# A change to a kernel

A Trainium2 kernel in Tile for eight cores. Each change is traced through the code before it is run; then its result is given, and at the end why.

## The inputs

From the reference program:

~~~python
kernel_name = 'mk_seq_preln_d2_jaxref_r8_b7c2e4'
~~~

The reference program's inputs, by name, type and shape, before any split over the cores:

~~~text
L0_attn_x: bfloat16 [8, 1024, 128]
L0_attn_Wq: bfloat16 [256, 128]
L0_attn_Wkv_down: bfloat16 [64, 128]
L0_attn_Wk_up: bfloat16 [256, 64]
L0_attn_Wv_up: bfloat16 [256, 64]
L0_attn_Wo: bfloat16 [128, 256]
L0_ffn_gate_w: bfloat16 [14, 128]
L0_ffn_w1: bfloat16 [14, 128, 256]
L0_ffn_b1: bfloat16 [14, 256]
L0_ffn_w2: bfloat16 [14, 256, 128]
L0_ffn_b2: bfloat16 [14, 128]
L1_attn_Wq: bfloat16 [128, 128]
L1_attn_Wk: bfloat16 [128, 128]
L1_attn_Wv: bfloat16 [128, 128]
L1_attn_Wo: bfloat16 [128, 128]
L1_ffn_router_w: bfloat16 [8, 128]
L1_ffn_W1: bfloat16 [8, 128, 512]
L1_ffn_b1: bfloat16 [8, 512]
L1_ffn_W2: bfloat16 [8, 512, 128]
L1_ffn_b2: bfloat16 [8, 128]
~~~

## The kernel

This version passes the check below.

~~~python
import math
from concourse import mybir, bass
import concourse.tile as tile
F32 = mybir.dt.float32
BF = mybir.dt.bfloat16
U32 = mybir.dt.uint32
I32 = mybir.dt.int32
F16 = mybir.dt.float16
AF = mybir.ActivationFunctionType
ALU = mybir.AluOpType
AX = mybir.AxisListType
ET = mybir.EngineType
SIZES = (2, 2, 2, 1, 1)
NG = len(SIZES)
TM = max(SIZES)
GM = 128 * TM
MAIN = (("A", 0), ("A", 1), ("M", 0), ("A", 2), ("M", 1), ("A", 3), ("A", 4), ("M", 2), ("M", 3), ("M", 4))
CAP = 1280
FLAG_CAP = CAP
FLAG_OK = 65536
CSH = 0.5
def input_shard_spec():
    return {"L0_attn_x": (("core_a", "core_b", "hbm"), None, None)}
class K:
    pass
def kernel(tc, ins, outs):
    nc = tc.nc
    with (
        tc.tile_pool(name="wt", bufs=1) as wt,
        tc.tile_pool(name="sb", bufs=2) as sb,
        tc.tile_pool(name="big", bufs=3, space=bass.MemoryType.PSUM) as pbig,
        tc.tile_pool(name="pod", bufs=1, space=bass.MemoryType.PSUM) as pod,
        tc.tile_pool(name="pacc", bufs=1, space=bass.MemoryType.PSUM) as pacc,
        tc.tile_pool(name="pmisc", bufs=3, space=bass.MemoryType.PSUM) as pmisc,
        tc.tile_pool(name="dr", bufs=2, space=bass.MemoryType.DRAM) as dr,
    ):
        body(tc, nc, ins, outs, wt, sb, pbig, pod, pacc, pmisc, dr)
class Pace:
    def __init__(self):
        self.free = dict(a=0.0, p=0.0, d=0.0)
        self.live = []
    def add(self, gen, at=None, bias=0.0, overlap=False):
        e = K()
        e.gen, e.bias, e.overlap = gen, bias, overlap
        e.ready = self.now() if at is None else at
        self.live.append(e)
        return e
    def now(self):
        return self.free["a"]
    def step(self):
        e = min(self.live, key=lambda x: x.ready - x.bias)
        c = next(e.gen, None)
        if c is None:
            self.live.remove(e)
            return e
        act, pe, dve, lat = c
        t = e.ready
        start = t
        for r, d in (("p", pe), ("d", dve), ("a", act)):
            if d:
                start = max(t, self.free[r])
                self.free[r] = t = start + d
        e.ready = start if e.overlap else t + 0.35 + lat
        return e
def drain(*secs):
    live = list(secs)
    while live:
        live = [s for s in live if next(s, None) is not None]
def chain(*gens):
    for g in gens:
        yield from g
def body(tc, nc, ins, outs, wt, sb, pbig, pod, pacc, pmisc, dr):
    V, S, G, T, Y = nc.vector, nc.scalar, nc.gpsimd, nc.tensor, nc.sync
    def misc(shape=None, dt=F32):
        t = pmisc.tile([128, 512], F32, name="misc", tag="misc")
        return t if dt == F32 else t[:].bitcast(dt)
    x_bf = wt.tile([128, 8, 128], BF, name="x_bf")
    xin = ins["L0_attn_x"][0].rearrange("(t p) d -> p t d", p=128)
    for i in range(2):
        Y.dma_start(out=x_bf[:, 4 * i:4 * i + 4], in_=xin[:, 4 * i:4 * i + 4])
    def load(name, shape, src, q, pool=None, tag=None):
        t = (pool or wt).tile(shape, BF, name=name, **({"tag": tag} if tag else {}))
        q.dma_start(out=t[:], in_=src)
        return t
    wkd_n = load("wkd_n", [64, 128], ins["L0_attn_Wkv_down"][:, :], S)
    wku_n = load("wku_n", [128, 2, 64], ins["L0_attn_Wk_up"].rearrange("(c m) r -> m c r", m=128), S)
    wq_n = load("wq_n", [128, 2, 128], ins["L0_attn_Wq"].rearrange("(c m) d -> m c d", m=128), S)
    wvu_n = load("wvu_n", [128, 2, 64], ins["L0_attn_Wv_up"].rearrange("(c m) r -> m c r", m=128), S)
    idf = wt.tile([128, 128], F32, name="idf")
    idb = wt.tile([128, 128], BF, name="idb")
    G.memset(idf[:], 0.0)
    G.affine_select(out=idf[:], in_=idf[:], compare_op=ALU.not_equal, fill=1.0, base=0,
                    pattern=[[-1, 128]], channel_multiplier=1)
    V.tensor_copy(idb[:], idf[:])
    mhalf = wt.tile([128, 8], F32, name="mhalf")
    G.memset(mhalf[:], -0.5)
    def ln(x, n, outp, eps=1e-5):
        st = sb.tile([128, 8, 6], F32, name="stt", tag="st")
        mv = sb.tile([128, 8, 2], F32, name="mv", tag="mv")
        rs = sb.tile([128, 8], F32, name="rs", tag="rs")
        for t in range(n):
            V.bn_stats(st[:, t], x[:, t])
        for t in range(n):
            V.bn_aggr(mv[:, t], st[:, t])
        V.tensor_scalar(rs[:, :n], mv[:, :n, 1], eps, None, ALU.add)
        G.tensor_tensor(rs[:, :n], rs[:, :n], mhalf[:, :n], ALU.pow)
        for t in range(n):
            V.tensor_scalar(outp[:, t], x[:, t], mv[:, t, 0:1], rs[:, t:t + 1], ALU.subtract, ALU.mult)
    def transposed(name, srcs, kp, dst_shape, dt=BF, copy=V.tensor_copy):
        p = misc([128, 512], BF)
        off = 0
        for s_ in srcs:
            r = s_.shape[0]
            T.transpose(p[:kp, off:off + r], s_, idb[:r, :r])
            off += r
        d = wt.tile(dst_shape, dt, name=name)
        copy(d[:], p[:kp, :off])
        return d
    xn = sb.tile([128, 8, 128], BF, name="xn", tag="D", bufs=1)
    xnT = sb.tile([128, 1024], BF, name="xnT", tag="C", bufs=1)
    qT = wt.tile([128, 2, 1024], BF, name="qT")
    kT = wt.tile([128, 2, 1024], BF, name="kT")
    latT = sb.tile([64, 1024], BF, name="latT", tag="at")
    v33 = wt.tile([128, 8, 8, 33], BF, name="v33")
    rall = wt.tile([128, 8, 8], F32, name="rall")
    qms = [wt.tile([128, 8, GM], BF, name="qm%d" % i) for i in range(2)]
    G.memset(qms[0][:], 0.0)
    def qmask(g, eng):
        s = st[g]
        s.qm = qms[g % 2]
        for j in range(4):
            r = slice(32 * j, 32 * j + 32)
            eng.tensor_copy(s.qm[r].rearrange("p (c j) n -> p c j n", c=2)[:, :, j, :s.n], qT[r, :, s.q0:s.q0 + s.n])
    st = []
    for g in range(NG):
        s = K()
        s.g, s.tg, s.t0 = g, SIZES[g], sum(SIZES[:g])
        s.n, s.q0, s.tail, s.late = 128 * s.tg, 128 * s.t0, g >= 2, g >= 3
        s.posted = s.lin_state = s.lin_done = s.routed = False
        s.x3 = wt.tile([128, s.tg, 128], F32, name="x3_%d" % g)
        s.n3b = wt.tile([128, s.tg, 128], BF, name="n3b_%d" % g)
        s.lg = wt.tile([128, s.tg, 8], F32, name="lg8_%d" % g)
        s.oh1 = wt.tile([128, s.tg, 8], BF, name="oh1_%d" % g)
        s.ob = wt.tile([128, s.tg, 128], BF, name="ob%d" % g)
        s.ev = wt.tile([128, 8, s.n], BF, name="ev%d" % g)
        st.append(s)
    for hf in range(2):
        ln(x_bf[:, 4 * hf:4 * hf + 4], 4, xn[:, 4 * hf:4 * hf + 4])
        if hf == 0:
            wkdT = transposed("wkdT", [wkd_n[:]], 128, [128, 64], copy=S.copy)
            wkuT = transposed("wkuT", [wku_n[:, 0], wku_n[:, 1]], 64, [64, 256], copy=S.copy)
            wqT = transposed("wqT", [wq_n[:, 0], wq_n[:, 1]], 128, [128, 256], copy=S.copy)
            wvuT = transposed("wvuT", [wvu_n[:, 0], wvu_n[:, 1]], 64, [64, 256], copy=S.copy)
    G.memset(v33[:, :, :, 32:33], 1.0)
    G.memset(qms[1][:], 0.0)
    for hf in range(2):
        cs = slice(512 * hf, 512 * hf + 512)
        p = misc([128, 512], BF)
        for t in range(4):
            T.transpose(p[:, t * 128:(t + 1) * 128], xn[:, 4 * hf + t], idb[:])
        V.tensor_copy(xnT[:, cs], p[:, :512])
        p = misc([128, 512])
        T.matmul(p[:64, :], wkdT[:], xnT[:, cs], start=True, stop=True)
        S.copy(latT[:, cs], p[:64, :])
        for c in range(2):
            p = misc([128, 512])
            T.matmul(p[:], wqT[:, c * 128:(c + 1) * 128], xnT[:, cs], start=True, stop=True)
            S.copy(qT[:, c, cs], p[:])
            p = misc([128, 512])
            T.matmul(p[:], wkuT[:, c * 128:(c + 1) * 128], latT[:, cs], start=True, stop=True)
            V.tensor_copy(kT[:, c, cs], p[:])
        if hf == 0:
            qmask(0, V)
    def vproj(tp):
        p = misc([128, 512])
        for u in range(2):
            t = 2 * tp + u
            T.matmul(p[:, u * 256:(u + 1) * 256], latT[:, t * 128:(t + 1) * 128], wvuT[:], start=True, stop=True)
        V.tensor_copy(v33[:, 2 * tp:2 * tp + 2, :, :32], p[:].rearrange("p (u h m) -> p u h m", u=2, m=32))
    w1_n = wt.tile([128, 14, 256], BF, name="w1_n")
    V.tensor_copy(w1_n[0:1, 0, 0:1], xn[0:1, 0, 0:1])
    Y.dma_start(out=w1_n[:], in_=ins["L0_ffn_w1"].rearrange("e d f -> d e f"))
    b1_n = sb.tile([128, 4096], BF, name="b1_n", tag="wb0")
    G.memset(b1_n[:], 0.0)
    Y.dma_start(out=b1_n[0:1, :3584], in_=ins["L0_ffn_b1"].rearrange("e f -> (e f)").unsqueeze(0))
    wo_n = load("wo_n", [128, 256], ins["L0_attn_Wo"][:, :], Y)
    gw_n = load("gw_n", [14, 128], ins["L0_ffn_gate_w"][:, :], Y)
    w2_n = load("w2_n", [128, 14, 2, 128], ins["L0_ffn_w2"].rearrange("e (c f) d -> f e c d", f=128), Y)
    b2_n = load("b2_n", [14, 128], ins["L0_ffn_b2"][:, :], Y)
    lw_n = {}
    for nm in ("Wq", "Wk", "Wv", "Wo"):
        lw_n[nm] = load("l" + nm, [128, 128], ins["L1_attn_" + nm][:, :], Y)
    rw_n = load("rw_n", [8, 128], ins["L1_ffn_router_w"][:, :], Y)
    W1_n = load("W1_n", [128, 8, 512], ins["L1_ffn_W1"].rearrange("e d f -> d e f"), Y)
    B1_n = sb.tile([128, 4096], BF, name="B1_n", tag="wb0")
    G.memset(B1_n[:], 0.0)
    Y.dma_start(out=B1_n[0:1, :], in_=ins["L1_ffn_b1"].rearrange("e f -> (e f)").unsqueeze(0))
    W2_n = load("W2_n", [128, 8, 4, 128], ins["L1_ffn_W2"].rearrange("e (c f) d -> f e c d", f=128), Y)
    B2_n = load("B2_n", [8, 128], ins["L1_ffn_b2"][:, :], Y)
    B2z = wt.tile([128, 1024], BF, name="B2z")
    G.memset(B2z[:], 0.0)
    Y.dma_start(out=B2z[0:1, :], in_=ins["L1_ffn_b2"].rearrange("e d -> (e d)").unsqueeze(0))
    tri = wt.tile([128, 128], BF, name="tri")
    G.memset(tri[:], 1.0)
    G.affine_select(out=tri[:], in_=tri[:], compare_op=ALU.is_ge, fill=0.0, base=0,
                    pattern=[[1, 128]], channel_multiplier=-1)
    negc = wt.tile([128, 128], BF, name="negc")
    G.memset(negc[:], -1.0 / 128.0)
    posc = wt.tile([128, 128], BF, name="posc")
    G.memset(posc[:], 1.0 / (128.0 * CSH))
    mone = wt.tile([128, 8], F32, name="mone")
    G.memset(mone[:], -1.0)
    ebase = wt.tile([128, 32], F32, name="ebase")
    G.memset(ebase[:], math.e)
    iota = wt.tile([128, 16], F32, name="iota")
    G.iota(iota[:], pattern=[[1, 16]], base=0, channel_multiplier=0, allow_small_or_imprecise_dtypes=True)
    bd9 = wt.tile([128, 16, 9], F32, name="bd9")
    G.memset(bd9[:], 1.0)
    G.affine_select(out=bd9[:], in_=bd9[:], compare_op=ALU.is_ge, fill=0.0, base=0,
                    pattern=[[-8, 16], [0, 9]], channel_multiplier=1)
    G.affine_select(out=bd9[:], in_=bd9[:], compare_op=ALU.is_ge, fill=0.0, base=7,
                    pattern=[[8, 16], [0, 9]], channel_multiplier=-1)
    rvar = wt.tile([128, 4], F32, name="rvar")
    V.tensor_reduce(rvar[:], bd9[:, :, 0].rearrange("p (r j) -> p j r", j=4), AX.X, ALU.add)
    io_f = sb.tile([128, 1024], F32, name="io_f", tag="at")
    G.iota(io_f[:], pattern=[[1, 1024]], base=0, channel_multiplier=0, allow_small_or_imprecise_dtypes=True)
    slots = wt.tile([128, 1024], F16, name="slots")
    G.tensor_copy(slots[:], io_f[:])
    iop = wt.tile([128, 8], F32, name="iop")
    G.iota(iop[:], pattern=[[128, 8]], base=0, channel_multiplier=1, allow_small_or_imprecise_dtypes=True)
    ioe = wt.tile([128, 8], F32, name="ioe")
    G.iota(ioe[:], pattern=[[128, 8]], base=0, channel_multiplier=0, allow_small_or_imprecise_dtypes=True)
    tris = wt.tile([128, 128], BF, name="tris")
    G.memset(tris[:], 1.0)
    G.affine_select(out=tris[:], in_=tris[:], compare_op=ALU.is_gt, fill=0.0, base=0,
                    pattern=[[1, 128]], channel_multiplier=-1)
    ones = wt.tile([128, 128], BF, name="ones")
    G.memset(ones[:], 1.0)
    lstate0 = wt.tile([128, 16, 9], F32, name="lstate")
    lst = [lstate0]
    G.memset(lstate0[:], 0.0)
    W = K()
    def late_weights():
        for tp in range(1, 4):
            vproj(tp)
            yield (0, .5, .6, 0)
        W.woT = transposed("woT", [wo_n[:, 0:128], wo_n[:, 128:256]], 128, [128, 256])
        yield (0, .25, .35, 0)
        W.gT = transposed("gT", [gw_n[:]], 128, [128, 14], F32)
        yield (0, .25, .35, 0)
        W.w1 = w1_n
        yield from absorb(w1_n, b1_n, 3584)
    def late_weights2():
        W.lqT = transposed("lqT", [lw_n["Wq"][:]], 128, [128, 128])
        W.lkT = transposed("lkT", [lw_n["Wk"][:]], 128, [128, 128])
        yield (0, .25, .35, 0)
        W.lkvT = transposed("lkvT", [lw_n["Wk"][:], lw_n["Wv"][:]], 128, [128, 256])
        yield (0, .25, .35, 0)
        W.loT = transposed("loT", [lw_n["Wo"][:]], 128, [128, 128])
        W.rT = transposed("rT", [rw_n[:]], 128, [128, 8], F32)
        yield (0, .25, .35, 0)
        W.W1 = W1_n
        yield from absorb(W1_n, B1_n, 4096)
    def absorb(src, brow, ne):
        sf = src[:].rearrange("p e f -> p (e f)")
        for o in range(0, ne, 512):
            p = misc([128, 512])
            T.matmul(p[:], negc[:], sf[:, o:o + 512], start=True, stop=False)
            T.matmul(p[:], posc[:], brow[:, o:o + 512], start=False, stop=True)
            V.tensor_tensor(sf[:, o:o + 512], sf[:, o:o + 512], p[:], ALU.add)
            yield (0, .55, .6, 0)
    scale = 32 ** -0.5
    def wide(s):
        return pbig.tile([128, 512], F32, name="wide", tag="big") if s.late else misc()
    def ecopy(s, out, in_):
        (S.copy if s.tail else V.tensor_copy)(out, in_)
    def attention(g):
        s = st[g]
        tg, n = s.tg, s.n
        s.an = sb.tile([128, TM, 8, 32], BF, name="an", tag="an")
        S.preload_act_table_set("exp_and_others")
        hs = 8 // tg
        hh_ = hs // 2
        state = K()
        def pv(c, kt, hf, P):
            if kt == 0 and hf == 0:
                state.od = pod.tile([128, 8, 33], F32, name="od", tag="od")
            od = state.od[:].rearrange("p (t h) m -> p t h m", t=tg)
            for u in range(hh_):
                h = hf * hh_ + u
                for t in range(tg):
                    T.matmul(od[:, t, h], P[:, u, t * 128:(t + 1) * 128], v33[:, kt, hs * c + h],
                             start=(kt == 0 and h == 0 and t == 0), stop=kt == 7, skip_group_check=True)
            if kt == 7 and hf == 1:
                r = rall[:, (s.t0 + c) if tg == 2 else s.t0].rearrange("p (t h) -> p t h", t=tg)
                V.reciprocal(r, od[:, :, :, 32])
                V.tensor_tensor(s.an[:, :tg, hs * c:hs * c + hs], od[:, :, :, :32],
                                r.unsqueeze(3).to_broadcast([128, tg, hs, 32]), ALU.mult)
        q = []
        for c in range(tg):
            for kt in range(8):
                for hf in range(2):
                    sp = pbig.tile([128, hh_, n], F32, name="sp", tag="big")
                    h0 = hs * c + hf * hh_
                    T.matmul(sp[:], kT[:, h0 // 4, kt * 128:(kt + 1) * 128], s.qm[:, h0:h0 + hh_, :n], start=True, stop=True)
                    P = sb.tile([128, hh_, n], BF, name="P", tag="P", bufs=6)
                    S.activation(P[:], sp[:], AF.Exp, scale=scale)
                    q.append((c, kt, hf, P))
                    if len(q) > 3:
                        pv(*q.pop(0))
                    yield (.49, .36, .03, 0)
                if c == tg - 1 and kt == 1 and g + 1 < NG:
                    qmask(g + 1, G)
        for a in q:
            pv(*a)
    def routing(lg, n):
        mx = sb.tile([128, TM, 8], F32, name="mx", tag="mx")
        ix = sb.tile([128, TM, 8], U32, name="ix", tag="ix")
        for t in range(n):
            V.max(mx[:, t], lg[:, t])
        for t in range(n):
            V.max_index(ix[:, t], mx[:, t], lg[:, t])
        return mx, ix
    def logits(s, n, gT, E, res, lg=None):
        tg = s.tg
        p = misc()
        for t in range(tg):
            T.transpose(p[:, t * 128:(t + 1) * 128], n[:, t], idf[:])
        nT = sb.tile([128, GM], F32, name="nT", tag="nT")
        ecopy(s, nT[:, :s.n], p[:, :s.n])
        res.nT = nT
        yield (0, .15 * tg, .17 * tg, 0)
        p = misc()
        for t in range(tg):
            T.matmul(p[:, t * E:(t + 1) * E], nT[:, t * 128:(t + 1) * 128], gT[:], start=True, stop=True)
        if lg is None:
            lg = sb.tile([128, TM, E], F32, name="lg", tag="lg%d" % E)
        V.tensor_copy(lg[:, :tg], p[:, :tg * E].rearrange("p (t e) -> p t e", e=E))
        res.lg = lg
        yield (0, .05, .1, 0)
    def post(g):
        s = st[g]
        tg, n = s.tg, s.n
        p = misc(dt=BF)
        for t in range(tg):
            for c in range(2):
                T.transpose(p[:, (c * tg + t) * 128:(c * tg + t + 1) * 128],
                            s.an[:, t, 4 * c:4 * c + 4].rearrange("p h m -> p (h m)"), idb[:])
        aT = sb.tile([128, 2, GM], BF, name="aT", tag="aT")
        V.tensor_copy(aT[:, :, :n], p[:, :2 * n].rearrange("p (c n) -> p c n", c=2))
        yield (0, .15 * tg, .2 * tg, 0)
        p = misc()
        for t in range(tg):
            for c in range(2):
                T.matmul(p[:, t * 128:(t + 1) * 128], aT[:, c, t * 128:(t + 1) * 128],
                         W.woT[:, c * 128:(c + 1) * 128], start=c == 0, stop=c == 1)
        s.x1 = sb.tile([128, TM, 128], F32, name="x1", tag="x1", bufs=3)
        V.tensor_tensor(s.x1[:, :tg], p[:, :n].rearrange("p (t d) -> p t d", d=128), x_bf[:, s.t0:s.t0 + tg], ALU.add)
        yield (0, .15 * tg, .2 * tg, 0)
        s.n1 = sb.tile([128, TM, 128], F32, name="nrm", tag="nrm", bufs=4)
        ln(s.x1, tg, s.n1)
        yield (0, 0, .55 * tg + .1, 1.0)
        r = K()
        yield from logits(s, s.n1, W.gT, 14, r)
        s.n1c = sb.tile([128, GM], BF, name="nTc", tag="nTc", bufs=3)
        V.tensor_scalar(s.n1c[:, :n], r.nT[:, :n], CSH, None, ALU.add)
        mx, ix = routing(r.lg, tg)
        ex = sb.tile([128, TM, 15], F32, name="ex", tag="ex")
        exx = ex[:, :tg]
        V.tensor_tensor(exx[:, :, :14], r.lg[:, :tg], mx[:, :tg, 0:1].to_broadcast([128, tg, 14]), ALU.subtract)
        V.tensor_tensor(exx[:, :, 14:15], mx[:, :tg, 1:2], mx[:, :tg, 0:1], ALU.subtract)
        S.activation(exx, exx, AF.Tanh, scale=0.5)
        oh = sb.tile([128, 2, TM, 14], F32, name="oh", tag="oh")
        for k in range(2):
            V.tensor_tensor(oh[:, k, :tg], iota[:, None, :14].to_broadcast([128, tg, 14]),
                            ix[:, :tg, k:k + 1].to_broadcast([128, tg, 14]), ALU.is_equal)
        yield (.1, 0, .15 * tg + .4, 0)
        z = sb.tile([128, TM, 4], F32, name="z", tag="z")
        zz = z[:, :tg]
        dn = sb.tile([128, TM, 15], F32, name="dn", tag="dn")
        V.tensor_scalar(dn[:, :tg], exx, -1.0, 1.0, ALU.mult, ALU.add)
        V.reciprocal(dn[:, :tg], dn[:, :tg])
        V.scalar_tensor_tensor(exx, exx, 1.0, dn[:, :tg], ALU.add, ALU.mult)
        yield (0, 0, .6, 0)
        V.tensor_reduce(zz[:, :, 1], exx[:, :, :14], AX.X, ALU.add)
        V.tensor_scalar(zz[:, :, 2:3], exx[:, :, 14:15], 1.0, None, ALU.add)
        V.scalar_tensor_tensor(zz[:, :, 2:3], zz[:, :, 1:2], 1e-10, zz[:, :, 2:3], ALU.mult, ALU.max)
        V.reciprocal(zz[:, :, 2], zz[:, :, 2])
        V.tensor_tensor(zz[:, :, 3:4], zz[:, :, 2:3], exx[:, :, 14:15], ALU.mult)
        for k in range(2):
            V.tensor_tensor(oh[:, k, :tg], oh[:, k, :tg], zz[:, :, 2 + k:3 + k].to_broadcast([128, tg, 14]), ALU.mult)
        ws = sb.tile([128, TM, 14], BF, name="ws", tag="ws")
        V.tensor_tensor(ws[:, :tg], oh[:, 0, :tg], oh[:, 1, :tg], ALU.add)
        yield (0, 0, .8, .2)
        p = misc(dt=BF)
        for t in range(tg):
            T.transpose(p[:14, t * 128:(t + 1) * 128], ws[:, t], idb[:])
        s.wT = sb.tile([14, GM], BF, name="wT", tag="wT", bufs=3)
        V.tensor_copy(s.wT[:, :n], p[:14, :n])
        d = dr.tile([14, n], BF, name="dw", tag="dw%d" % g)
        Y.dma_start(out=d[:], in_=s.wT[:, :n])
        wb = sb.tile([128, 16 * GM], BF, name="wb", tag="wb0")
        s.posted = True
        s.wb = wb[:, :14 * n].rearrange("p (e n) -> p e n", n=n)
        Y.dma_start(out=wb[:, :14 * n], in_=d[:].rearrange("e n -> (e n)").partition_broadcast(128))
        yield (0, .1, .2, 0)
    def moe0(g):
        s = st[g]
        tg, n = s.tg, s.n
        acc = pod.tile([128, 512], F32, name="acc", tag="od")
        for t in range(tg):
            T.matmul(acc[:, t * 128:(t + 1) * 128], s.wT[:, t * 128:(t + 1) * 128], b2_n[:],
                     start=t == 0, stop=False, skip_group_check=True)
        def second(e0, ne, hw):
            for e in range(ne):
                for c in range(2):
                    for t in range(tg):
                        T.matmul(acc[:, t * 128:(t + 1) * 128], hw[:, e, c, t * 128:(t + 1) * 128],
                                 w2_n[:, e0 + e, c], start=False, stop=(e0 + e == 13 and c == 1),
                                 skip_group_check=True)
        q = []
        ne = 2 // tg
        for i, e0 in enumerate(range(0, 14, ne)):
            hp = pbig.tile([128, ne, 2, n], F32, name="hp", tag="big")
            for e in range(ne):
                for c in range(2):
                    T.matmul(hp[:, e, c], W.w1[:, e0 + e, c * 128:(c + 1) * 128], s.n1c[:, :n], start=True, stop=True)
            hh = sb.tile([128, ne, 2, n], BF, name="hh", tag="hh", bufs=5)
            S.activation(hh[:], hp[:], AF.Gelu)
            hw = sb.tile([128, ne, 2, n], BF, name="hw", tag="hw", bufs=5)
            V.tensor_tensor(
                hw[:], hh[:], s.wb[:, e0:e0 + ne].unsqueeze(2).to_broadcast([128, ne, 2, n]), ALU.mult)
            q.append((e0, ne, hw))
            if len(q) > 3:
                second(*q.pop(0))
            yield (.49, .6, .25, 0)
        for a in q:
            second(*a)
        t1 = sb.tile([128, TM, 128], F32, name="t1", tag="t1")
        tt = t1[:, :tg]
        V.tensor_tensor(tt, acc[:, :n].rearrange("p (t d) -> p t d", d=128), s.n1[:, :tg], ALU.add)
        V.tensor_scalar(tt, tt, 100.0, -100.0, ALU.min, ALU.max)
        s.x2 = sb.tile([128, TM, 128], F32, name="x2", tag="x2", bufs=3)
        V.tensor_tensor(s.x2[:, :tg], tt, s.x1[:, :tg], ALU.add)
    def linattn(g):
        s = st[g]
        while g and not st[g - 1].lin_state:
            yield (0, 0, 0, .3)
        tg, n = s.tg, s.n
        lastg = g == NG - 1
        n2 = sb.tile([128, TM, 128], BF, name="n2", tag="n2")
        ln(s.x2, tg, n2)
        yield (0, 0, .55 * tg + .1, 1.0)
        p = misc(dt=BF)
        for t in range(tg):
            T.transpose(p[:, t * 128:(t + 1) * 128], n2[:, t], idb[:])
        n2T = sb.tile([128, GM], BF, name="n2T", tag="n2T")
        ecopy(s, n2T[:, :n], p[:, :n])
        yield (0, .15, .2, 0)
        p = misc()
        T.matmul(p[:, :n], W.lqT[:], n2T[:, :n], start=True, stop=True)
        T.matmul(p[:, n:2 * n], W.lkT[:], n2T[:, :n], start=True, stop=True)
        qk_ = sb.tile([128, 2 * GM], BF, name="qk", tag="qk")
        V.tensor_scalar(qk_[:, :2 * n], p[:, :2 * n], 0.0, 1e-6, ALU.max, ALU.add)
        qk = qk_[:, :2 * n].rearrange("p (a n) -> p a n", a=2)
        qv = sb.tile([128, TM, 4, 128], BF, name="qv", tag="qv")
        for j in range(4):
            V.tensor_scalar(qv[:, :tg, j], qk[:, 0].rearrange("p (t n) -> p t n", n=128), rvar[:, j:j + 1], None, ALU.mult)
        yield (0, .5, .5 * tg + .4, 0)
        p = misc()
        for t in range(tg):
            T.matmul(p[:, t * 256:(t + 1) * 256], n2T[:, t * 128:(t + 1) * 128], W.lkvT[:], start=True, stop=True)
        pk = p[:, :256 * tg].rearrange("p (t k) -> p t k", t=tg)
        kn = sb.tile([128, TM, 128], BF, name="kn", tag="kn")
        V.tensor_scalar(kn[:, :tg], pk[:, :, 0:128], 0.0, 1e-6, ALU.max, ALU.add)
        vn = sb.tile([128, TM, 16, 9], BF, name="vn", tag="vn")
        G.memset(vn[:, :, :, 8:9], 1.0)
        ecopy(s, vn[:, :tg, :, :8], pk[:, :, 128:256].rearrange("p t (h m) -> p t h m", m=8))
        yield (0, .3, .33 * tg, 0)
        p = misc()
        kvb = []
        for t in range(tg):
            if not (lastg and t == tg - 1):
                T.matmul(p[:, t * 144:(t + 1) * 144], kn[:, t], vn[:, t].rearrange("p h m -> p (h m)"), start=True, stop=True)
        for t in range(tg):
            kvb.append(None)
            if g or t:
                kvb[t] = sb.tile([128, 16, 9], BF, name="kvb", tag="kvb", bufs=4)
                G.tensor_tensor(kvb[t][:], lst[0][:], bd9[:], ALU.mult)
            if not (lastg and t == tg - 1):
                new = sb.tile([128, 16, 9], F32, name="lst", tag="lst", bufs=3)
                V.tensor_tensor(new[:].rearrange("p h m -> p (h m)"), lst[0][:].rearrange("p h m -> p (h m)"),
                                p[:, t * 144:(t + 1) * 144], ALU.add)
                lst[0] = new
        s.lin_state = True
        yield (0, .1, .25 * tg, .3)
        while g and not st[g - 1].lin_done:
            yield (0, 0, 0, .3)
        op = pacc.tile([128, TM, 16, 9], F32, name="lop", tag="acc")
        for t in range(tg):
            ts_ = slice(t * 128, (t + 1) * 128)
            at = sb.tile([128, 4, 4, 128], BF, name="at", tag="at")
            for r in range(4):
                sp = wide(s)
                T.matmul(sp[:], qk[32 * r:32 * r + 32, 1, ts_],
                         qv[32 * r:32 * r + 32, t].rearrange("p j n -> p (j n)"), start=True, stop=True)
                spv = sp[:].rearrange("p (j n) -> p j n", n=128)
                tri4 = tri[:, None, :].to_broadcast([128, 4, 128])
                if s.tail and r % 2:
                    raw = sb.tile([128, 4, 128], BF, name="raw", tag="raw")
                    S.copy(raw[:], spv)
                    G.tensor_tensor(at[:, r], raw[:], tri4, ALU.mult)
                else:
                    V.tensor_tensor(at[:, r], spv, tri4, ALU.mult)
                if r % 2:
                    yield (0, .5, 1.2, 0)
            if kvb[t] is not None:
                T.matmul(op[:, t].rearrange("p h m -> p (h m)"), qk[:, 0, ts_], kvb[t][:].rearrange("p h m -> p (h m)"),
                         start=t == 0, stop=False, skip_group_check=True)
            for h in range(16):
                T.matmul(op[:, t, h], at[:, h // 4, h % 4], vn[:, t, h],
                         start=kvb[t] is None and t == 0 and h == 0, stop=True, skip_group_check=True)
        yield (0, .5, .05, 0)
        dd = sb.tile([128, TM, 16], F32, name="dd", tag="dd")
        V.tensor_scalar(dd[:, :tg], op[:, :tg, :, 8], 1e-6, None, ALU.add)
        V.reciprocal(dd[:, :tg], dd[:, :tg])
        on = sb.tile([128, TM, 16, 8], BF, name="on", tag="on")
        V.tensor_tensor(on[:, :tg], op[:, :tg, :, :8], dd[:, :tg].unsqueeze(3).to_broadcast([128, tg, 16, 8]), ALU.mult)
        s.lin_done = True
        yield (0, 0, .8, 0)
        p = misc(dt=BF)
        for t in range(tg):
            T.transpose(p[:, t * 128:(t + 1) * 128], on[:, t].rearrange("p h m -> p (h m)"), idb[:])
        oT = sb.tile([128, GM], BF, name="oT", tag="oT")
        ecopy(s, oT[:, :n], p[:, :n])
        yield (0, .1, .2, 0)
        p = misc()
        for t in range(tg):
            T.matmul(p[:, t * 128:(t + 1) * 128], oT[:, t * 128:(t + 1) * 128], W.loT[:], start=True, stop=True)
        V.tensor_tensor(s.x3[:, :tg], p[:, :n].rearrange("p (t d) -> p t d", d=128), s.x2[:, :tg], ALU.add)
        yield (0, .1, .3, 0)
    def route1(g):
        s = st[g]
        tg = s.tg
        n3 = sb.tile([128, TM, 128], F32, name="nrm", tag="nrm", bufs=4)
        ln(s.x3, tg, n3)
        V.tensor_scalar(s.n3b[:, :tg], n3[:, :tg], CSH, None, ALU.add)
        yield (0, 0, .55 * tg + .1, 1.0)
        r = K()
        yield from logits(s, n3, W.rT, 8, r, s.lg)
        mx, ix = routing(r.lg, tg)
        V.tensor_tensor(s.oh1[:, :tg], iota[:, None, :8].to_broadcast([128, tg, 8]),
                        ix[:, :tg, 0:1].to_broadcast([128, tg, 8]), ALU.is_equal)
        s.routed = True
        yield (0, 0, .15 * tg + .1, 0)
    def ffn(g):
        s = st[g]
        tg, n = s.tg, s.n
        ohb = s.oh1
        diag = sb.tile([128, TM, 8, 128], BF, name="diag", tag="D", bufs=1)
        for t in range(tg):
            V.tensor_tensor(diag[:, t], idb[:, None, :].to_broadcast([128, 8, 128]),
                                               ohb[:, t].unsqueeze(2).to_broadcast([128, 8, 128]), ALU.mult)
        p = misc(dt=BF)
        for t in range(tg):
            T.transpose(p[:8, t * 128:(t + 1) * 128], ohb[:, t], idb[:])
        mT = sb.tile([8, GM], BF, name="mT", tag="mT", bufs=3)
        ecopy(s, mT[:, :n], p[:8, :n])
        yield (0, .1, 1.2 * tg + .2, 0)
        xm = sb.tile([128, 8, TM, 128], BF, name="xmd", tag="C", bufs=1)
        for t in range(tg):
            for eg in range(2):
                p = wide(s)
                T.matmul(p[:], s.n3b[:, t], diag[:, t, 4 * eg:4 * eg + 4], start=True, stop=True)
                ecopy(s, xm[:, 4 * eg:4 * eg + 4, t], p[:].rearrange("p (e n) -> p e n", e=4))
            yield (1.0 if s.tail else 0, .55, 0 if s.tail else 1.2, 0)
        hr = sb.tile([128, 4, GM], BF, name="hrd", tag="hrd", bufs=1)
        for hf in range(2):
            hp = wide(s)
            for e in range(8):
                for c in range(2):
                    o = (2 * hf + c) * 128
                    T.matmul(hp[:, c * n:(c + 1) * n], W.W1[:, e, o:o + 128], xm[:, e, :tg],
                             start=e == 0 and c == 0, stop=e == 7, skip_group_check=True)
            src = hp[:, :2 * n].rearrange("p (c n) -> p c n", c=2)
            if s.tail:
                S.activation(hr[:, 2 * hf:2 * hf + 2, :n], src, AF.Relu)
            else:
                V.tensor_scalar(hr[:, 2 * hf:2 * hf + 2, :n], src, 0.0, None, ALU.max)
            yield (.6 if s.tail else 0, 1.1 * tg, 0 if s.tail else .6, 0)
        ob = s.ob
        ye = sb.tile([128, TM, 8, 128], BF, name="ye", tag="wb0")
        for t in range(tg):
            for eg in range(2):
                p = wide(s)
                for c in range(4):
                    T.matmul(p[:], hr[:, c, t * 128:(t + 1) * 128], W2_n[:, 4 * eg:4 * eg + 4, c],
                             start=c == 0, stop=c == 3)
                ecopy(s, ye[:, t, 4 * eg:4 * eg + 4], p[:].rearrange("p (e n) -> p e n", e=4))
            yield (1.0 if s.tail else 0, 2.2, 0 if s.tail else 1.2, 0)
        acc = misc()
        for t in range(tg):
            av = acc[:, t * 128:(t + 1) * 128]
            T.matmul(av, mT[:, t * 128:(t + 1) * 128], B2_n[:], start=t == 0, stop=False, skip_group_check=True)
            for e in range(8):
                T.matmul(av, diag[:, t, e], ye[:, t, e], start=False, stop=e == 7, skip_group_check=True)
        V.tensor_tensor(ob[:], acc[:, :n].rearrange("p (t d) -> p t d", d=128), s.x3[:, :tg], ALU.add)
        send(g)
        yield (0, 1.0, .4, 0)
    def ffn_half(hf):
        tiles = [(s, t) for s in st for t in range(s.tg) if (s.t0 + t) // 4 == hf]
        gs = [s for s in st if s.t0 // 4 == hf]
        while not all(s.routed for s in gs):
            yield (0, 0, 0, .4)
        late = hf == 1
        k = [0]
        def evac(out, in_, relu=False):
            k[0] += 1
            if k[0] % 3:
                S.activation(out, in_, AF.Relu if relu else AF.Copy)
            elif relu:
                V.tensor_scalar(out, in_, 0.0, None, ALU.max)
            else:
                V.tensor_copy(out, in_)
        def bank():
            return pbig.tile([128, 512], F32, name="wide", tag="big") if late else misc()
        ev_c = (.33, 0, .2, 0)
        def cost(pe, n):
            return (ev_c[0] * n, pe, ev_c[2] * n, 0)
        p = misc()
        for i, (s, t) in enumerate(tiles):
            for j in range(i):
                T.matmul(p[:, 8 * i:8 * i + 8], ones[:], tiles[j][0].oh1[:, tiles[j][1]],
                         start=False, stop=False, skip_group_check=True)
            T.matmul(p[:, 8 * i:8 * i + 8], tris[:], s.oh1[:, t], start=i == 0, stop=True, skip_group_check=True)
        sl = sb.tile([128, 4, 8], F32, name="sl", tag="sl")
        V.tensor_tensor(sl[:], p[:, :32].rearrange("p (t e) -> p t e", e=8), ioe[:, None, :].to_broadcast([128, 4, 8]), ALU.add)
        for s in gs:
            o = s.t0 - 4 * hf
            V.tensor_tensor(sl[:, o:o + s.tg], sl[:, o:o + s.tg], s.oh1[:], ALU.mult)
        slot = sb.tile([128, 4], F32, name="slot", tag="slot")
        V.tensor_reduce(slot[:], sl[:], AX.X, ALU.add)
        yield (0, .3, .6, 0)
        D = sb.tile([128, 4, 1024], BF, name="D", tag="D", bufs=1)
        for i in range(4):
            V.tensor_scalar(D[:, i], slots[:], slot[:, i:i + 1], None, ALU.is_equal)
        p = misc()
        for i in range(4):
            T.matmul(p[:, i * 128:(i + 1) * 128], slot[:, i:i + 1].to_broadcast([128, 128]), idf[:], start=True, stop=True)
        srow = sb.tile([128, 512], F16, name="srow", tag="srow", bufs=1)
        evac(srow[:], p[:])
        yield (.5, .9, 1.6, 0)
        xg = sb.tile([128, 1024], BF, name="xg", tag="xg", bufs=1)
        for eg in range(2):
            p = bank()
            for i, (s, t) in enumerate(tiles):
                T.matmul(p[:], s.n3b[:, t], D[:, i, 512 * eg:512 * eg + 512], start=i == 0, stop=i == 3)
            evac(xg[:, 512 * eg:512 * eg + 512], p[:])
            yield cost(1.0, 1)
        C = sb.tile([128, 8, 512], BF, name="C", tag="C", bufs=1)
        Y_ = sb.tile([128, 8, 128], BF, name="Y_", tag="Y_", bufs=1)
        hrs = {}
        def second(eg):
            p = bank()
            T.matmul(p[:], ones[:], B2z[:, 512 * eg:512 * eg + 512], start=True, stop=False, skip_group_check=True)
            for e in range(4 * eg, 4 * eg + 4):
                for c in range(4):
                    T.matmul(p[:, (e % 4) * 128:(e % 4 + 1) * 128], hrs[e][:, c], W2_n[:, e, c], start=False, stop=c == 3,
                             skip_group_check=True)
            evac(Y_[:, 4 * eg:4 * eg + 4], p[:].rearrange("p (e d) -> p e d", e=4))
        for e in range(8):
            p = bank()
            for c in range(4):
                T.matmul(p[:, c * 128:(c + 1) * 128], W.W1[:, e, c * 128:(c + 1) * 128], xg[:, e * 128:(e + 1) * 128],
                         start=True, stop=True)
            hrs[e] = sb.tile([128, 4, 128], BF, name="hr", tag="hr", bufs=6)
            evac(hrs[e][:].rearrange("p c n -> p (c n)"), p[:], True)
            V.tensor_scalar(C[:, e], srow[:], iop[:, e:e + 1], None, ALU.is_equal)
            yield cost(.35, 1)
            if e == 5:
                second(0)
                yield cost(1.3, 1)
        second(1)
        yield cost(1.3, 1)
        for s in gs:
            acc = misc()
            for t in range(s.tg):
                i = s.t0 + t - 4 * hf
                for e in range(8):
                    T.matmul(acc[:, t * 128:(t + 1) * 128], C[:, e, i * 128:(i + 1) * 128], Y_[:, e], start=e == 0, stop=e == 7)
            V.tensor_tensor(s.ob[:], acc[:, :s.n].rearrange("p (t d) -> p t d", d=128), s.x3[:], ALU.add)
            send(s.g)
            yield (0, .6 * s.tg, .2 * s.tg, 0)
    def send(g):
        s = st[g]
        ev = s.ev
        with tc.collective(replica_groups=[list(range(8))], shared_outs=[ev[:]], sems=1) as cc:
            (recv,) = cc.sems
            inc = cc.remote_dma_broadcast_einops(ev[:], s.ob[:].rearrange("p t d -> p (t d)"), remote_sem=recv,
                                                 repeat="R p f -> S p R f")
            cc.wait_inc(recv, inc, acquire=[ev[:]])
        o = outs[0].rearrange("b (t p) d -> p b t d", p=128)
        for b in range(8):
            Y.dma_start(out=o[:, b, s.t0:s.t0 + s.tg], in_=ev[:, b].rearrange("p (t d) -> p t d", d=128))
    fi = wt.tile([128, 2], I32, name="fi")
    def flags():
        while not all(s.routed for s in st):
            yield (0, 0, 0, .5)
        rf = rall[:].rearrange("p a b -> p (a b)")
        ok = sb.tile([128, 64], F32, name="ok", tag="ok", bufs=1)
        V.tensor_scalar(ok[:], rf, 1e-30, None, ALU.is_ge)
        V.scalar_tensor_tensor(ok[:], rf, 1e25, ok[:], ALU.is_le, ALU.mult)
        okc = sb.tile([128, 2], F32, name="okc", tag="okc", bufs=1)
        V.tensor_reduce(okc[:, 0:1], ok[:], AX.X, ALU.add)
        okb = sb.tile([128, 2], BF, name="okb", tag="okb", bufs=1)
        V.tensor_copy(okb[:, 0:1], okc[:, 0:1])
        p = misc()
        for s in st:
            for t in range(s.tg):
                i = s.t0 + t
                T.matmul(p[:, 8 * (i // 4):8 * (i // 4) + 8], ones[:], s.oh1[:, t], start=i == 0, stop=i % 4 == 3,
                         skip_group_check=True)
        T.matmul(p[:, 16:17], ones[:], okb[:, 0:1], start=False, stop=True, skip_group_check=True)
        mine = wt.tile([128, 16], F32, name="fl_mine")
        G.memset(mine[:, 10:], 0.0)
        cnt = sb.tile([128, 17], F32, name="cnt", tag="cnt", bufs=1)
        V.tensor_copy(cnt[:], p[:, :17])
        V.tensor_tensor(mine[:, 0:8], cnt[:, 0:8], cnt[:, 8:16], ALU.add)
        V.tensor_copy(mine[:, 8:9], cnt[:, 16:17])
        V.tensor_reduce(mine[:, 9:10], cnt[:, 0:16], AX.X, ALU.max)
        V.tensor_scalar(mine[:, 9:10], mine[:, 9:10], 128.5, None, ALU.is_ge)
        every = wt.tile([128, 8, 16], F32, name="fl_every")
        with tc.collective(replica_groups=[list(range(8))], shared_outs=[every[:]], sems=1) as cc:
            (recv,) = cc.sems
            inc = cc.remote_dma_broadcast_einops(every[:], mine[:], remote_sem=recv, repeat="R p f -> S p R f")
            cc.wait_inc(recv, inc, acquire=[every[:]])
        yield (0, 0, .5, 0)
        tot = sb.tile([128, 16], F32, name="tot", tag="tot", bufs=1)
        V.tensor_reduce(tot[:, :10], every[:, :, :10].rearrange("p r e -> p e r"), AX.X, ALU.add)
        fl = sb.tile([128, 4], F32, name="fl", tag="fl", bufs=1)
        V.tensor_reduce(fl[:, 0:1], tot[:, :8], AX.X, ALU.max)
        V.tensor_scalar(fl[:, 0:1], fl[:, 0:1], FLAG_CAP + 0.5, None, ALU.is_ge)
        V.tensor_scalar(fl[:, 1:2], tot[:, 8:9], FLAG_OK - 0.5, None, ALU.is_le)
        V.tensor_tensor(fl[:, 0:1], fl[:, 0:1], fl[:, 1:2], ALU.max)
        V.tensor_tensor(fl[:, 0:1], fl[:, 0:1], tot[:, 9:10], ALU.max)
        V.tensor_scalar(fl[:, 0:1], fl[:, 0:1], 0.5, None, ALU.is_ge)
        V.tensor_copy(fi[:], fl[:, 0:2])
        yield (0, 0, .5, 0)
    def safe_attention(g):
        s = st[g]
        qmask(g, G)
        s.an = sb.tile([128, TM, 8, 32], BF, name="an", tag="an")
        for t in range(s.tg):
            od = pod.tile([128, 8, 33], F32, name="sod", tag="od")
            for h in range(8):
                sps = []
                mm = sb.tile([128, 2], F32, name="mm", tag="mm")
                for u in range(2):
                    sp = pbig.tile([128, 512], F32, name="ssp", tag="big")
                    T.matmul(sp[:], s.qm[:, h, t * 128:(t + 1) * 128], kT[:, h // 4, u * 512:(u + 1) * 512],
                             start=True, stop=True)
                    V.tensor_reduce(mm[:, u:u + 1], sp[:], AX.X, ALU.max)
                    sps.append(sp)
                nb = sb.tile([128, 1], F32, name="nb", tag="nb")
                V.tensor_reduce(nb[:], mm[:], AX.X, ALU.max)
                V.tensor_scalar(nb[:], nb[:], -scale, None, ALU.mult)
                P = sb.tile([128, 8, 128], BF, name="sP", tag="xg", bufs=1)
                for u in range(2):
                    S.activation(P[:, 4 * u:4 * u + 4], sps[u][:].rearrange("p (k n) -> p k n", k=4), AF.Exp,
                                 bias=nb[:], scale=scale)
                pT = misc(dt=BF)
                for kt in range(8):
                    T.transpose(pT[:, kt * 128:(kt + 1) * 128], P[:, kt], idb[:])
                PT = sb.tile([128, 1024], BF, name="sPT", tag="Y_", bufs=1)
                V.tensor_copy(PT[:], pT)
                for kt in range(8):
                    T.matmul(od[:, h], PT[:, kt * 128:(kt + 1) * 128], v33[:, kt, h],
                             start=(h == 0 and kt == 0), stop=kt == 7, skip_group_check=True)
            r = sb.tile([128, 8], F32, name="sr", tag="sr")
            V.reciprocal(r[:], od[:, :, 32])
            V.tensor_tensor(s.an[:, t], od[:, :, :32], r[:].unsqueeze(2).to_broadcast([128, 8, 32]), ALU.mult)
    def recompute():
        lst[0] = lstate0
        for g in range(NG):
            st[g].lin_state = st[g].lin_done = False
        for g in range(NG):
            safe_attention(g)
            drain(post(g))
            drain(moe0(g))
            drain(linattn(g))
            drain(route1(g))
    def capacity():
        a = sb.tile([128, 8, 8], F32, name="ca", tag="ca", bufs=1)
        for s in st:
            for t in range(s.tg):
                c = s.t0 + t
                m = sb.tile([128, 4], F32, name="cm", tag="cm")
                V.tensor_reduce(m[:, 0:1], s.lg[:, t], AX.X, ALU.max)
                e = sb.tile([128, 8], F32, name="ce", tag="ce")
                V.tensor_scalar(e[:], s.lg[:, t], m[:, 0:1], None, ALU.subtract)
                S.activation(e[:], e[:], AF.Exp)
                V.tensor_reduce(m[:, 1:2], e[:], AX.X, ALU.add)
                V.reciprocal(m[:, 1:2], m[:, 1:2])
                V.tensor_scalar(a[:, c], s.oh1[:, t], m[:, 1:2], None, ALU.mult)
        every = sb.tile([128, 8, 64], F32, name="cev", tag="at")
        room = sb.tile([128, 16 * GM], BF, name="croom", tag="wb0")[:].bitcast(F32)
        room2 = sb.tile([128, 16 * GM], BF, name="croom2", tag="wb0")[:].bitcast(F32)
        with tc.collective(replica_groups=[list(range(8))], shared_outs=[every[:]], sems=1) as cc:
            (recv,) = cc.sems
            inc = cc.remote_dma_broadcast_einops(every[:], a[:].rearrange("p t e -> p (t e)"), remote_sem=recv,
                                                 repeat="R p f -> S p R f")
            cc.wait_inc(recv, inc, acquire=[every[:]])
        A = every[:].rearrange("p r (t e) -> p (r t) e", e=8)
        def count(th, kp):
            V.tensor_tensor(kp, A, th[:, None, :].to_broadcast([128, 64, 8]), ALU.is_ge)
            c = sb.tile([128, 8], F32, name="cc", tag="cc")
            V.tensor_reduce(c[:], kp.rearrange("p a e -> p e a"), AX.X, ALU.add)
            cb = sb.tile([128, 8], BF, name="ccb", tag="ccb")
            V.tensor_copy(cb[:], c[:])
            p = misc()
            T.matmul(p[:, :8], ones[:], cb[:], start=True, stop=True)
            return p
        lo = sb.tile([128, 8], F32, name="clo", tag="clo", bufs=1)
        hi = sb.tile([128, 8], F32, name="chi", tag="chi", bufs=1)
        V.memset(lo[:], 0.0)
        V.memset(hi[:], 2.0)
        keep = room[:, 0:512].rearrange("p (a e) -> p a e", e=8)
        for _ in range(30):
            mid = sb.tile([128, 8], F32, name="cmid", tag="cmid")
            V.tensor_tensor(mid[:], lo[:], hi[:], ALU.add)
            V.tensor_scalar(mid[:], mid[:], 0.5, None, ALU.mult)
            p = count(mid, keep)
            d = sb.tile([128, 2, 8], F32, name="cd", tag="cd")
            over = sb.tile([128, 8], F32, name="cov", tag="cov")
            V.tensor_scalar(over[:], p[:, :8], CAP + 0.5, None, ALU.is_ge)
            V.tensor_tensor(d[:, 0], mid[:], lo[:], ALU.subtract)
            V.tensor_tensor(d[:, 0], d[:, 0], over[:], ALU.mult)
            V.tensor_tensor(d[:, 1], hi[:], mid[:], ALU.subtract)
            V.tensor_tensor(d[:, 1], d[:, 1], over[:], ALU.mult)
            V.tensor_tensor(lo[:], lo[:], d[:, 0], ALU.add)
            V.tensor_tensor(hi[:], mid[:], d[:, 1], ALU.add)
        p = count(hi, keep)
        need = sb.tile([128, 8], F32, name="cne", tag="cne", bufs=1)
        V.tensor_scalar(need[:], p[:, :8], -1.0, float(CAP), ALU.mult, ALU.add)
        tie = room[:, 512:1024].rearrange("p (a e) -> p a e", e=8)
        V.tensor_tensor(tie, A, lo[:, None, :].to_broadcast([128, 64, 8]), ALU.is_ge)
        pos = room[:, 1024:1536].rearrange("p (a e) -> p a e", e=8)
        V.tensor_scalar(pos, A, 0.0, None, ALU.is_gt)
        V.tensor_tensor(tie, tie, pos, ALU.mult)
        V.tensor_tensor(tie, tie, keep, ALU.subtract)
        tb = sb.tile([128, 64, 8], BF, name="ctb", tag="xg", bufs=1)
        V.tensor_copy(tb[:], tie)
        within = misc()
        T.matmul(within[:], tri[:], tb[:].rearrange("p a e -> p (a e)"), start=True, stop=True)
        total = misc()
        T.matmul(total[:], ones[:], tb[:].rearrange("p a e -> p (a e)"), start=True, stop=True)
        V.tensor_copy(pos, total[:].rearrange("p (a e) -> p a e", e=8))
        run = room2[:, 0:520].rearrange("p (a e) -> p a e", e=8)
        V.memset(run[:, 0], 0.0)
        for i in range(64):
            V.tensor_tensor(run[:, i + 1], run[:, i], pos[:, i], ALU.add)
        V.tensor_tensor(pos, within[:].rearrange("p (a e) -> p a e", e=8), run[:, :64], ALU.add)
        V.tensor_tensor(pos, pos, need[:, None, :].to_broadcast([128, 64, 8]), ALU.is_le)
        V.tensor_tensor(pos, pos, tie, ALU.mult)
        V.tensor_tensor(keep, keep, pos, ALU.add)
        pid = V.partition_id()
        kept = sb.tile([128, 8, 8], F32, name="ckl", tag="ckl", bufs=1)
        V.tensor_copy(kept[:], keep[:, bass.ds(pid * 8, 8)])
        lost = sb.tile([128, 8], F32, name="clst", tag="clst", bufs=1)
        V.tensor_reduce(lost[:], kept[:], AX.X, ALU.add)
        V.tensor_scalar(lost[:], lost[:], -1.0, 1.0, ALU.mult, ALU.add)
        V.tensor_tensor(kept[:, :, 0], kept[:, :, 0], lost[:], ALU.add)
        for s in st:
            V.tensor_copy(s.oh1[:], kept[:, s.t0:s.t0 + s.tg])
    def tailchain(g):
        ends = [h for h in range(2) if st[g].t0 + st[g].tg == 4 * h + 4]
        return chain(linattn(g), route1(g), *([flags()] if g == NG - 1 else []), *[ffn_half(h) for h in ends])
    with tc.manual_schedule(engines={ET.Activation}):
        vproj(0)
        pace = Pace()
        pace.add(chain(late_weights(), late_weights2()))
        for kind, g in MAIN:
            s = st[g]
            while kind == "M" and not s.posted:
                pace.step()
            e = pace.add((attention if kind == "A" else moe0)(g), bias=.5, overlap=True)
            e.ready = max(e.ready, pace.now())
            while pace.step() is not e or e in pace.live:
                pass
            pace.free["d"] += .6
            pace.add(post(g) if kind == "A" else tailchain(g), at=pace.now() + 1.5)
        while pace.live:
            pace.step()
    soft = nc.values_load(fi[0:1, 1:2], min_val=0, max_val=1)
    rare = nc.values_load(fi[0:1, 0:1], min_val=0, max_val=1)
    with tc.If(rare != 0):
        with tc.If(soft != 0):
            recompute()
        capacity()
        for g in range(NG):
            drain(ffn(g))
~~~

## The check

Each version is built for the chip and then run in the instruction-level simulator with its race detector on. The run must end, and the outputs must be finite and agree with the reference within bounds. A version can fail by a data race, a semaphore race, a deadlock, NaN or inf, wrong values, a read of memory that it has not written, or a refusal by the build. The simulator fills memory that was never written with NaN and refuses most reads of bytes that still belong to an earlier tile. Tile gives a tile its slot at its first write; tiles of one tag take their slots in the order in which the code first writes them, while other ready work may be reordered; a deadlock over slots is found when the kernel is built.

## Change 1, to the kernel above

~~~diff
--- before.py
+++ after.py
@@ -883,7 +883,7 @@
             s = st[g]
             while kind == "M" and not s.posted:
                 pace.step()
-            e = pace.add((attention if kind == "A" else moe0)(g), bias=.5, overlap=True)
+            e = pace.add((attention if kind == "A" else moe0)(g), bias=-3.0, overlap=True)
             e.ready = max(e.ready, pace.now())
             while pace.step() is not e or e in pace.live:
                 pass
~~~

### Trace

1. The diff has one hunk, in the MAIN loop. `pace.add(..., bias=.5, overlap=True)` becomes `bias=-3.0`. No tile, shape, bank, semaphore or index is edited. What moves is the Python order in which generator steps are emitted. That fixes the Activation order (`manual_schedule(engines={ET.Activation})`) and the first-write order of tags used in main or background sections, such as misc, big, nrm, nT, wb0, x1, x2, n2T, qk, vn, an.

2. Pick rule: `min(self.live, key=lambda x: x.ready - x.bias)`. A main section now scores ready+3.0 instead of ready-0.5. First trip: `late_weights` has ready 0 (score 0), attention(0) has ready 0 (score 3). Late weights step until their ready passes 3, then attention takes one step. It starts at the advanced `free["p"]`, so its own ready jumps near 3 and the background leads again. In effect there is about one main step per 3 units of background work, until the background empties.

3. Can the Python loop spin for ever? `while pace.step() is not e or e in pace.live` needs e to be picked. Waiting generators yield `(0, 0, 0, .3)` to `(0, 0, 0, .5)`, and `e.ready = t + 0.35 + lat` adds .65 to .85 per pick. After a handful of picks a spinner exceeds main's score. The loop `while kind == "M" and not s.posted` has no live main section, so post(g) is stepped until `s.posted = True`. Both loops end.

4. Is anything read before its producer is emitted? attention(0) calls pv after more than three queued steps, reading `v33[:, kt]`. vproj(1..3) are the first three late steps, costing about .6 DVE each, so they are emitted before attention's first step. `W.woT`, `W.gT`, and the in-place update of `w1_n` in `absorb` also move ahead of post(0) and moe0(0). The second absorb is eight steps of .6, and post(0) starts only after 32 attention steps. The move makes these producers earlier, never later.

5. Do wb0 slots (bufs=2) close a cycle? Order: b1_n, B1_n, wb(0) to wb(4). wb(0) needs the reads of b1_n by absorb, which use PE and DVE only. wb(2) needs M0 finished, and MAIN puts A2 after M0. wb(3) needs M1, which precedes A3. wb(4) needs M2, which is emitted after post(4) has begun. Its writer is a Sync DMA, and its only readers are in moe0(4), after M2 and M3. No Activation instruction ahead of M2's Gelus depends on wb(4).

6. x1, nTc and wT have three slots. After A4 the live groups are 2, 3 and 4, exactly three, and group 1 was released by M1. nrm has four: n1 of groups 2, 3, 4, plus one n3. A further n3 waits only for n3(0) or n3(1), whose readers are PE transposes and DVE ops with no Activation copy (`s.tail` is false there). When n3(2) appears, M2 has already released n1(2).

7. A harder case is qk and vn with two slots in linattn. linattn(4) may pass the `lin_state` gate while linattn(2) is still in its `raw` loop. Then the `S.copy` into vn(4) would sit before linattn(2)'s `S.copy(raw...)` and wait for vn(2). Does bias -3 bring this nearer? tailchain(2) is live when M3 starts. M3 and M4 are seven steps each, and each step now yields to about 3 units of background. linattn(2) carries roughly 8 to 10 units of DVE work, so it ends during M3, before linattn(4) exists. The old bias let main run ahead; this one widens the distance.

8. Similar question for nT (two slots) held over the yield in `logits`, with an Activation copy waiting on a third. That needs three sections whose nT reads are unfinished at the same time. post(3) is largely drained during A4's first steps, so fewer sections coincide than before.

9. PSUM: sp, hp and the late wide tiles on `big` are evacuated in the step that allocates them. The misc tiles are as well. `od` and `acc` are used only by main sections, which remain serial. `lop` is guarded by `lin_done`. No accumulation group crosses another section in its own bank.

10. ffn_half(0) now lands earlier in A3. Its hr tag has six slots: e=0..5 fill them, then `second(0)` frees four before e=6. D and C (bufs=1) follow xn and xnT, whose readers were emitted in the prologue. Collectives keep one emission order, shared by all cores.

11. Weighing: no value or data dependency changes here, only interleaving, and with it the first-write order of tags and the Activation order. The riskiest new access is the early tail Activation copy into vn(4). It is held back by `while g and not st[g - 1].lin_state` together with the starved M3 and M4. The forecast is a pass, with a slot deadlock as the residual risk.

Verdict before the run: it passes the check (chance of passing: 86 in 100).

### Result

The version passed the check.

## Why change 1 passed

A near version read memory that it had not written, or went out of bounds:

~~~text
concourse.bass_interp.WorkerFailure: Worker process crashed during simulation: 1 (exit code 1), 2 (exit code 1), 3 (exit code 1), 4 (exit code 1), 5 (exit code 1), 6 (exit code 1), 7 (exit code 1), 8 (exit code 1)
Worker 1 raised RuntimeError: Attempt to read data for sbuf tensor v33_139 (id: 19) accessed memory that's partially uninitialized
(The other workers' errors are in this exception's `raised`, and on stderr.)
~~~

From that version to this one:

~~~diff
--- before.py
+++ after.py
@@ -884,5 +884,5 @@
             while kind == "M" and not s.posted:
                 pace.step()
-            e = pace.add((attention if kind == "A" else moe0)(g), bias=4.0, overlap=True)
+            e = pace.add((attention if kind == "A" else moe0)(g), bias=-3.0, overlap=True)
             e.ready = max(e.ready, pace.now())
             while pace.step() is not e or e in pace.live:
~~~

The place that broke in the near version is `v33`. Before pacing, `vproj(0)` writes kt 0 and 1. `vproj(1)` to `vproj(3)` are background steps, and Python emission order alone puts them before the matmuls that read `v33[:, kt, ...]`. The rule, from the code, is `min(self.live, key=lambda x: x.ready - x.bias)`.

With -3.0 the late section scores 0, 1.45 and 2.9 before its three projections. Attention scores 3.0, so all of `v33` is written before its first step.

With 4.0, attention scores -4, and its ready rises to .39, then by .49 a step. Its eighth step is picked at ready 3.33, score -.67, still below the late section's 0. That step makes `pv(*q.pop(0))` take the fifth queued item, kt 2, before `vproj(1)` has been emitted. This fits the message `v33_139 ... partially uninitialized`: only the ones column `v33[:, :, :, 32:33]` had been written there. The message names no reading instruction, so that first `pv` at kt 2 is the likely one. In the starting kernel, .5 lets only two attention steps pass before `vproj(1)`.

On a chip. No chip run of this version is shown, and a pass in the simulator leaves that open.

The trace in hindsight. Step 4 decided it: the three projections "are emitted before attention's first step", which the recount confirms (0, 1.45, 2.9 against 3.0).

Step 2, "its own ready jumps near 3": it becomes 4.03, since the third projection leaves `free["d"]` at 4.0 and the DVE cost adds .03.

Step 9, "`od` and `acc` are used only by main sections": `safe_attention` and the `moe0` call in `recompute` also take tag `od`, after pacing.

Step 11 names vn(4) as the riskiest access; the one that broke in the near version is `v33`.

Steps 7, 8 and 10 estimate interleavings without replaying `Pace`. The pass settles that this build has no slot deadlock, but not those estimates.

To carry over. When a priority in a Python-side emission scheduler changes, replay the first picks with real costs and check that each background producer is emitted before the first foreground read of its bytes, counting any queue that delays the read.
